# A change to a kernel

A Trainium2 kernel in Tile for eight cores. Each change is traced through the code before it is run; then its result is given, and at the end why.

## The inputs

From the reference program:

~~~python
kernel_name = 'mk_adj_resnorm_d4_adj_r2_913527'
~~~

The reference program's inputs, by name, type and shape, before any split over the cores:

~~~text
x: bfloat16 [128, 128, 128]
adj: bfloat16 [128, 128, 128]
L0_gnn_W_q: bfloat16 [128, 128]
L0_gnn_W_k: bfloat16 [128, 128]
L0_gnn_W_v: bfloat16 [128, 128]
L0_gnn_W_e: bfloat16 [8, 1]
L0_gnn_W_o: bfloat16 [128, 128]
L1_gnn_w_se: bfloat16 [3, 128]
L1_gnn_b_se: bfloat16 [3]
L1_gnn_conv1_w: bfloat16 [128, 128, 1]
L1_gnn_bn1_g: bfloat16 [128]
L1_gnn_bn1_b: bfloat16 [128]
L1_gnn_bn1_m: bfloat16 [128]
L1_gnn_bn1_v: bfloat16 [128]
L1_gnn_conv2_w: bfloat16 [128, 128, 17]
L1_gnn_bn2_g: bfloat16 [128]
L1_gnn_bn2_b: bfloat16 [128]
L1_gnn_bn2_m: bfloat16 [128]
L1_gnn_bn2_v: bfloat16 [128]
L1_gnn_w_msg: bfloat16 [128, 128]
L1_gnn_b_msg: bfloat16 [128]
L1_gnn_w_ih: bfloat16 [384, 256]
L1_gnn_b_ih: bfloat16 [384]
L1_gnn_w_hh: bfloat16 [384, 128]
L1_gnn_b_hh: bfloat16 [384]
L2_gnn_W_w: bfloat16 [128, 128]
L2_gnn_W_b: bfloat16 [128]
L2_gnn_a_w: bfloat16 [256]
L2_gnn_a_b: bfloat16 [1]
L3_gnn_W: bfloat16 [128, 128]
L3_gnn_a: bfloat16 [4, 64]
~~~

## The kernel

This version passes the check below. Parts that the changes do not touch are left out, as marked.

~~~python
from concourse import mybir
import concourse.bass as bass
BF = mybir.dt.bfloat16
F32 = mybir.dt.float32
AF = mybir.ActivationFunctionType
OP = mybir.AluOpType
NB = 16
G = 4
NG = NB // G
EPS = 1e-5
BUFS = {"mm": 3, "tr": 2, "S0": 1, "S1": 1, "S2": 1, "S3": 1}
SEED = 0
OFFS = (15.0, 10.0, 5.0, 0.0, 15.0)
def input_shard_spec():
    sh = (("core_a", "core_b", "hbm"), None, None)
    return {"x": sh, "adj": sh}
class Lazy:
    def __init__(self, pool, shape, dt, tag, bufs):
        self.pool, self.shape, self.dt, self.tag, self.bufs = pool, shape, dt, tag, bufs
        self.t = None
        self.writers, self.readers = [], []
        self.left = 0
        self.free = None
    def take(self):
        if self.t is None and self.tag == "tr":
            big, n = self.shape
            i = n[0] % self.bufs
            n[0] += 1
            self.t = big[:, 512 * i:512 * i + 512]
        elif self.t is None:
            kw = {} if self.bufs is None else {"bufs": self.bufs}
            self.t = self.pool.tile(self.shape, self.dt, name=self.tag, tag=self.tag, **kw)
    def __getitem__(self, k):
        return self.t[k]
class Op:
    __slots__ = ("g", "eng", "fn", "writes", "deps", "cols", "ready", "tiles", "end", "by", "tail", "n", "left", "succ",
                 "name")
class Plan:
    LAT, SAME = 0.16, 0.07
    def __init__(self):
        self.ops = []
        self.psum = None
    def op(self, g, eng, reads=(), writes=(), after=(), cols=0, ready=0.0, name=""):
        o = Op()
        o.g, o.eng, o.cols, o.ready, o.writes, o.name = g, eng, cols, ready, list(writes), name
        o.deps = {}
        for d, lat in after:
            o.deps[d] = lat
        for t in reads:
            for d in t.writers:
                o.deps.setdefault(d, None)
            t.readers.append(o)
        for t in writes:
            for d in t.writers:
                if 'P' in eng and 'P' in d.eng:
                    o.deps.setdefault(d, -1)
            t.writers.append(o)
        o.tiles = list({id(t): t for t in list(reads) + list(writes)}.values())
        o.n = len(self.ops)
        self.ops.append(o)
        def reg(fn):
            o.fn = fn
            return o
        return reg
    def prepare(self):
        for o in self.ops:
            o.succ, o.tail, o.by, o.end = [], 0.0, None, 0.0
            o.left = len(o.deps)
        for o in self.ops:
            for d in o.deps:
                d.succ.append(o)
        for o in reversed(self.ops):
            m = min(o.eng.values())
            o.tail = m + 0.15 + max([s.tail for s in o.succ], default=0.0)
        tl = {}
        for o in self.ops:
            for t in o.tiles:
                t.left = 0
                t.free = None
                tl[id(t)] = t
        for o in self.ops:
            for t in o.tiles:
                t.left += 1
        self.held = {}
    def schedule(self, offs, window, log=None):
        self.prepare()
        free = {e: 0.0 for e in "PVAGY"}
        tick, cnt = 3.413, {}
        def pe_rate(t):
            return 1.0 if cnt.get(int(t / tick) - 1, 0) >= 3060 else 1.625
        hist, queue = {}, {}
        for o in self.ops:
            for t in o.writes:
                t.avail, t.on, t.free, t.last = 0.0, t.bufs is None, None, 0.0
                if t.bufs is not None:
                    q = queue.setdefault((o.g, t.tag), [])
                    if t not in q:
                        q.append(t)
        def claims(o):
            new = [t for t in o.writes if not t.on]
            for t in list(new):
                if t.pool is self.psum:
                    for r in t.readers:
                        for w in r.writes:
                            if not w.on and w not in new:
                                new.append(w)
            seen = {}
            for t in new:
                q = queue[(o.g, t.tag)]
                k = seen.get(t.tag, 0)
                seen[t.tag] = k + 1
                if q[k] is not t:
                    return None
                h = hist.setdefault(t.tag, [])
# ... lines 115 to 118 left out
        def start_time(o, t, n):
            h = hist[t.tag]
            i = len(h) - t.bufs
            return h[i].free + self.LAT if i >= 0 else 0.0
        ready = [o for o in self.ops if o.left == 0]
        order = []
        while ready:
            cands = []
            for o in ready:
                new = claims(o)
                if new is None:
                    continue
                t0 = o.ready
                for t in o.writes:
                    t0 = max(t0, t.avail if t.on else start_time(o, t, 0))
                for e, dur in o.eng.items():
                    ts = t0
                    for d, lat in o.deps.items():
                        if lat is None:
                            lat = self.SAME if d.by == e else self.LAT
                        elif lat < 0:
                            lat = 0.0
                        ts = max(ts, d.end + lat)
                    s = max(ts, free[e])
                    if e == 'P':
                        dur = dur * pe_rate(s)
                    cands.append((s, s + dur, e, o, new))
            if not cands:
                raise RuntimeError("stuck", [(o.g, o.n, [(t.tag, t.on) for t in o.writes]) for o in ready])
            m = min(c[0] for c in cands)
            pick = min((c for c in cands if c[0] <= m + window),
                       key=lambda c: (-(c[3].tail + offs[c[3].g]), c[0], c[3].n))
            pick = min((c for c in cands if c[3] is pick[3]), key=lambda c: c[1])
            s, end, e, o, new = pick
            ready.remove(o)
            o.by, o.end = e, end
            free[e] = end
            if e == 'P':
                x = s
                while x < end - 1e-9:
                    k = int(x / tick + 1e-9)
                    y = min(end, (k + 1) * tick)
                    cnt[k] = cnt.get(k, 0) + o.cols * (y - x) / (end - s)
                    x = y
            for t in new:
                t.on = True
                t.avail = start_time(o, t, 0)
                hist[t.tag].append(t)
                queue[(o.g, t.tag)].pop(0)
            for t in o.tiles:
                t.left -= 1
                t.last = max(t.last, end)
                if t.left == 0:
                    t.free = t.last
# ... lines 173 to 176 left out
            order.append((o, new))
            if log is not None:
                log.append((s, end, e, o))
        if len(order) != len(self.ops):
            raise RuntimeError("stuck")
        return order, max(o.end for o in self.ops)
def pe(*parts):
    t = sum(c * max(0.025, n / 1950.0 + 0.004) for c, n, r in parts)
    w = sum(c * n * r / 128.0 for c, n, r in parts)
    return {'P': t}, w
def sl_(b):
    return slice(b * 128, (b + 1) * 128)
def build(tc, ins, outs, issue=True):
    nc = tc.nc
    V, S, P, T, SY = nc.vector, nc.scalar, nc.gpsimd, nc.tensor, nc.sync
    out = outs[0]
    EN = {'V': V, 'A': S, 'G': P}
    K = Plan()
    def bc(ap, shape):
        return ap.to_broadcast(shape)
    def cp(e, o, i):
        if e == 'A':
            S.copy(o, i)
        else:
            EN[e].tensor_copy(o, i)
# ... lines 202 to 205 left out
    ):
        K.psum = ps_
        def W(shape, tag, bufs, dt=BF):
            return Lazy(wk, shape, dt, tag, bufs)
        def mm(tag="mm"):
            return Lazy(ps_, [128, 512], F32, tag, BUFS[tag])
        trb, trn = ps_.tile([128, 1024], BF, name="trb"), [0]
        def tr():
            return Lazy(ps_, (trb, trn), BF, "tr", BUFS["tr"])
        def Cn(shape, name, dt=BF):
            return Lazy(cst, shape, dt, name, None)
        EV = {'V': .33, 'A': .49}
        EF = {'V': .60, 'A': .48}
        TT = {'V': .335, 'G': 1.11}
        X = [Cn([128, G, 128], f"X{g}") for g in range(NG)]
        A = [Cn([128, G, 128], f"A{g}") for g in range(NG)]
        SYT, ACT = [0.0], [0.0]
        def load(t, dst, src, q, when=None):
            c = SYT if q is SY else ACT
            c[0] += 0.38
            o = K.op(NG, {'Y' if q is SY else 'A': .38 if q is SY else .1}, [], [t], name="load")
            o(lambda e, q=q, dst=dst, src=src, t=t: q.dma_start(out=t[dst] if dst is not None else t[:], in_=src))
            t.writers[-1].ready = 0.0
            t.writers[-1].eng = {'Y' if q is SY else 'A': .38}
            return t
        def arrive(t):
            return t
        def ld(g):
            for tl, nm in ((X[g], "x"), (A[g], "adj")):
                load(tl, None, ins[nm][g * G:(g + 1) * G, :, :].rearrange("b n d -> n b d"), SY)
        def lw(name, shape, src, q):
            return load(Cn(shape, name), None, src, q)
# ... lines 238 to 240 left out
        wv = lw("wv", [128, 128], ins["L0_gnn_W_v"][:, :], S)
        we = lw("we", [128, 8], ins["L0_gnn_W_e"][:, :].rearrange("h o -> o h").to_broadcast([128, 8]), S)
        wo = lw("wo", [128, 128], ins["L0_gnn_W_o"][:, :], S)
        ld(1)
        vec = Cn([128, 128], "vec")
        K.op(NG, {'G': .15}, [], [vec])(lambda e: P.memset(vec[:], 0.0))
        k = 0
        for nm in ("bn1_g", "bn1_b", "bn1_m", "bn1_v", "bn2_g", "bn2_b", "bn2_m", "bn2_v"):
            load(vec, (slice(k, k + 1), slice(None)), ins["L1_gnn_" + nm][:].unsqueeze(0), SY)
            k += 1
        load(vec, (slice(8, 11), slice(None)), ins["L1_gnn_b_ih"][:].rearrange("(r p) -> r p", p=128), SY)
        load(vec, (slice(11, 14), slice(None)), ins["L1_gnn_b_hh"][:].rearrange("(r p) -> r p", p=128), SY)
        load(vec, (slice(14, 15), slice(None)), ins["L2_gnn_a_w"][128:256].unsqueeze(0), SY)
        load(vec, (slice(15, 16), slice(None)), ins["L2_gnn_W_b"][:].unsqueeze(0), SY)
        w1 = lw("w1", [128, 128], ins["L1_gnn_conv1_w"][:, :, :].rearrange("o i t -> o (i t)"), SY)
        w2 = lw("w2", [128, 128 * 17], ins["L1_gnn_conv2_w"][:, :, :].rearrange("o i t -> o (i t)"), SY)
        wse = Cn([128, 128], "wse")
        K.op(NG, {'G': .15}, [], [wse])(lambda e: P.memset(wse[:], 0.0))
        load(wse, (slice(0, 3), slice(None)), ins["L1_gnn_w_se"][:, :], SY)
        wms = lw("wms", [128, 128], ins["L1_gnn_w_msg"][:, :], SY)
        bmsg = lw("bmsg", [1, 128], ins["L1_gnn_b_msg"][:].unsqueeze(0), SY)
        wih = lw("wih", [128, 3, 256], ins["L1_gnn_w_ih"][:, :].rearrange("(r p) f -> p r f", p=128), SY)
        whh = lw("whh", [128, 3, 128], ins["L1_gnn_w_hh"][:, :].rearrange("(r p) f -> p r f", p=128), SY)
        ld(2)
        ww = lw("ww", [128, 128], ins["L2_gnn_W_w"][:, :], SY)
        w3 = lw("w3", [128, 128], ins["L3_gnn_W"][:, :], SY)
        a12 = Cn([128, 2], "a12")
        for h in range(4):
            for j in range(2):
                load(a12, (slice(32 * h, 32 * h + 32), slice(j, j + 1)),
                     ins["L3_gnn_a"][h, 32 * j:32 * j + 32].unsqueeze(1), SY)
        ld(3)
        loads = {id(o) for o in K.ops if o.name == "load"}
        I = Cn([128, 128], "I")
        @K.op(NG, {'V': .1}, [], [I])
        def _(e):
            V.memset(I[:], 0.0)
        @K.op(NG, {'G': .25}, [I], [I])
        def _(e):
            P.affine_select(out=I[:], in_=I[:], compare_op=OP.not_equal, fill=1.0, base=0,
                            pattern=[[-1, 128]], channel_multiplier=1)
        C, I3, Ih = Cn([128, 128], "C"), Cn([128, 128], "I3"), Cn([128, 128], "Ih")
        Iq = Cn([128, 2, 8, 16], "Iq")
        K.op(NG, {'V': .1}, [], [Iq])(lambda e: V.memset(Iq[:], 0.0))
        for p in range(2):
            @K.op(NG, {'V': .12}, [I, Iq], [Iq])
            def _(e, p=p):
                V.tensor_scalar(Iq[:, p, p::2, :], I[:].rearrange("p (h e) -> p h e", h=8)[:, p::2, :], 0.25, None, OP.mult)
        WI = [Cn([128, 4, 128], f"WI{i}") for i in range(2)]
        for h in range(8):
            @K.op(NG, {'V': .15}, [I, we], [WI[h // 4]])
            def _(e, h=h):
                V.tensor_scalar(WI[h // 4][:, h % 4, :], I[:], we[:, h:h + 1], None, OP.mult)
        K.op(NG, {'V': .12}, [I], [C])(lambda e: V.tensor_scalar(C[:], I[:], -1.0 / 128, None, OP.add))
        K.op(NG, {'V': .12}, [I], [I3])(lambda e: V.tensor_scalar(I3[:], I[:], 3.0, None, OP.mult))
        K.op(NG, {'V': .12}, [I], [Ih])(lambda e: V.tensor_scalar(Ih[:], I[:], 0.5, None, OP.mult))
        neg1, one1, mhalf = Cn([3, 512], "neg1"), Cn([1, 128], "one1"), Cn([128, 4], "mhalf", F32)
        K.op(NG, {'G': .3}, [], [neg1])(lambda e: P.memset(neg1[:], -1.0))
        K.op(NG, {'G': .1}, [], [one1])(lambda e: P.memset(one1[:], 1.0))
        K.op(NG, {'G': .1}, [], [mhalf])(lambda e: P.memset(mhalf[:], -0.5))
        wqk = Cn([128, 2, 128], "wqk")
        wkv = Cn([128, 2, 128], "wkv")
        woC = Cn([128, 128], "woC")
        pq = mm()
        t_, c_ = pe((2, 128, 128))
        @K.op(NG, t_, [wq, Iq], [pq], cols=c_)
        def _(e):
            for p in range(2):
                T.matmul(pq[:, sl_(p)], lhsT=wq[:], rhs=Iq[:, p].rearrange("p h e -> p (h e)"), start=True, stop=True)
        K.op(NG, {'V': .35, 'A': .3}, [pq], [wqk])(lambda e: cp(e, wqk[:].rearrange("p a b -> p (a b)"), pq[:, 0:256]))
        pk = mm()
        @K.op(NG, t_, [wkk, wv, I], [pk], cols=c_)
        def _(e):
            T.matmul(pk[:, 0:128], lhsT=wkk[:], rhs=I[:], start=True, stop=True)
            T.matmul(pk[:, 128:256], lhsT=wv[:], rhs=I[:], start=True, stop=True)
# ... lines 316 to 318 left out
        K.op(NG, t1_, [wo, C], [po_], cols=c1_)(
            lambda e: T.matmul(po_[:, 0:128], lhsT=wo[:], rhs=C[:], start=True, stop=True))
        K.op(NG, {'V': .2, 'A': .2}, [po_], [woC])(lambda e: cp(e, woC[:], po_[:, 0:128]))
        pv = tr()
        K.op(NG, t1_, [vec, I], [pv], cols=c1_)(lambda e: T.transpose(pv[:, 0:128], vec[:], I[:]))
        vc, vb = Cn([128, 16], "vc", F32), Cn([128, 16], "vb")
        K.op(NG, {'V': .15}, [pv], [vc])(lambda e: V.tensor_copy(vc[:], pv[:, 0:16]))
        K.op(NG, {'V': .15}, [pv], [vb])(lambda e: V.tensor_copy(vb[:], pv[:, 0:16]))
        sc, vv, bi, gb = (Cn([128, n], nm, F32) for n, nm in ((2, "sc"), (2, "vv"), (2, "bi"), (4, "gb")))
        K.op(NG, {'V': .1}, [vc], [vv])(lambda e: V.tensor_scalar(vv[:], vc[:, 3:8:4], EPS, None, OP.add))
        K.op(NG, {'G': .9}, [vv, mhalf], [vv])(lambda e: P.tensor_tensor(vv[:], vv[:], mhalf[:, 0:2], OP.pow))
        K.op(NG, {'V': .1}, [vc, vv], [sc])(lambda e: V.tensor_tensor(sc[:], vc[:, 0:5:4], vv[:], OP.mult))
        @K.op(NG, {'V': .25}, [vc, sc], [bi])
        def _(e):
            V.tensor_tensor(bi[:], vc[:, 2:7:4], sc[:], OP.mult)
            V.tensor_tensor(bi[:], vc[:, 1:6:4], bi[:], OP.subtract)
        @K.op(NG, {'V': .6}, [vc], [gb])
        def _(e):
            V.tensor_tensor(gb[:, 0:2], vc[:, 8:10], vc[:, 11:13], OP.add)
            V.tensor_scalar(gb[:, 0:2], gb[:, 0:2], 0.5, None, OP.mult)
            V.tensor_scalar(gb[:, 2:3], vc[:, 13:14], 0.5, None, OP.mult)
            V.tensor_tensor(gb[:, 3:4], vc[:, 10:11], gb[:, 2:3], OP.add)
        w1s, w2s = Cn([128, 128], "w1s"), Cn([128, 128, 17], "w2s")
        K.op(NG, {'V': .15}, [w1, sc], [w1s])(lambda e: V.tensor_scalar(w1s[:], w1[:], sc[:, 0:1], None, OP.mult))
        @K.op(NG, {'V': 1.0, 'A': 2.1}, [w2, sc], [w2s])
        def _(e):
            o, i = w2s[:].rearrange("p i t -> p (i t)"), w2[:]
            if e == 'A':
                S.activation(o, i, AF.Copy, scale=sc[:, 1:2])
            else:
                V.tensor_scalar(o, i, sc[:, 1:2], None, OP.mult)
# ... lines 350 to 352 left out
        def _(e):
            T.transpose(p1[:, 0:128], w1s[:], I[:])
            T.transpose(p1[:, 128:256], wse[:], I[:])
            T.transpose(p1[:, 256:384], wms[:], I[:])
        @K.op(NG, {'V': .45}, [p1], [w1T, wseT, wmT])
        def _(e):
            V.tensor_copy(w1T[:], p1[:, 0:128])
            V.tensor_copy(wseT[:], p1[:, 128:131])
            V.tensor_copy(wmT[:], p1[:, 256:384])
# ... lines 362 to 367 left out
            def _(e, q=q, n=n, pp=pp):
                for t in range(n):
                    T.transpose(pp[:, sl_(t)], w2s[:, :, 4 * q + t], I[:])
# ... lines 371 to 379 left out
            def _(e, four=four, pp=pp):
                for n, (kind, g_, c2) in enumerate(four):
                    src = wih[:, g_, sl_(c2)] if kind == "i" else whh[:, g_, :]
                    T.transpose(pp[:, sl_(n)], src, I[:])
# ... lines 384 to 393 left out
        def _(e):
            T.matmul(p4[:, 0:128], lhsT=whh[:, 2, :], rhs=Ih[:], start=True, stop=True)
            T.matmul(p4[:, 128:256], lhsT=ww[:], rhs=C[:], start=True, stop=True)
            T.matmul(p4[:, 256:257], lhsT=ww[:], rhs=vb[:, 14:15], start=True, stop=True)
        @K.op(NG, {'V': .4}, [p4], [wh2, wwC])
        def _(e):
            V.tensor_copy(wh2[:, 0, :], p4[:, 0:128])
            V.tensor_copy(wwC[:], p4[:, 128:257])
# ... lines 402 to 406 left out
        def _(e):
            V.memset(wbC[:], 0.0)
            V.tensor_copy(wbC[:, 0:128], p5[0:1, 0:128])
# ... lines 410 to 413 left out
            def _(e, h=h):
                V.tensor_copy(sel[32 * h:32 * h + 32, :, 32 * h], a12[32 * h:32 * h + 32, :])
        p6 = tr()
        K.op(NG, t1_, [w3, I], [p6], cols=128)(lambda e: T.transpose(p6[:, 0:128], w3[:], I[:]))
        K.op(NG, {'V': .15}, [p6], [w3T])(lambda e: V.tensor_copy(w3T[:], p6[:, 0:128]))
        p7 = mm()
        @K.op(NG, t_, [w3T, sel], [p7], cols=256)
        def _(e):
            for j in range(2):
                T.matmul(p7[:, sl_(j)], lhsT=w3T[:], rhs=sel[:, j, :], start=True, stop=True)
        wa, w3e = Cn([128, 2, 128], "wa"), Cn([128, 132], "w3e")
        K.op(NG, {'V': .35}, [p7], [wa])(lambda e: V.tensor_copy(wa[:].rearrange("p a b -> p (a b)"), p7[:, 0:256]))
        @K.op(NG, {'V': .3}, [w3, wa], [w3e])
        def _(e):
            V.tensor_copy(w3e[:, 0:128], w3[:])
            V.tensor_copy(w3e[:, 128:132], wa[:, 1, 0:128:32])
        h1p = [Cn([128, G, 144], f"h1p{i}") for i in range(NG)]
        for i in range(NG):
            K.op(NG, {'G': .5}, [], [h1p[i]])(lambda e, i=i: P.memset(h1p[i][:], 0.0))
        res = [Cn([128, G * 128], f"res{g}") for g in range(NG)]
        ev = [cst.tile([128, 8, G * 128], BF, name=f"ev{g}") for g in range(NG)]
        ov = out[:, :, :].rearrange("(r x b) (n t) d -> (b n) r x (t d)", r=8, b=2, t=2)
        ccs = []
        def group(g):
            def op(*a, **k):
                return K.op(g, *a, **k)
            def turn(x, tag, bufs):
                p = tr()
                @op(t4_, [x, I], [p], cols=c4_)
                def _(e):
                    for b in range(G):
                        T.transpose(p[:, sl_(b)], x[:, b, :], I[:])
                xt = W([128, 512], tag, bufs)
                op(EV, [p], [xt])(lambda e: cp(e, xt[:], p[:]))
                return xt
            def rstd(src, n, eps, tag):
                r = W([128, n], tag, 3, F32)
                t = W([128, n], tag + "t", 3, F32)
                op({'G': .16}, [src], [t])(lambda e: P.tensor_scalar(t[:], src[:], 1.0 / 128, eps, OP.mult, OP.add))
                op({'G': .98}, [t, mhalf], [r])(lambda e: P.tensor_tensor(r[:], t[:], mhalf[:, 0:n], OP.pow))
                return r
            def ln(y, eps, tag, psum):
                ss = W([128, G], "ss", 3, F32)
                junk = W([128, 128], "junk", 2)
                @op({'A': 1.0}, [y], [ss, junk])
                def _(e):
                    for b in range(G):
                        S.activation(junk[:], y[:, sl_(b)] if psum else y[:, b, :], AF.Square, accum_out=ss[:, b:b + 1])
                r = rstd(ss, G, eps, "lnr")
                xn = W([128, G, 128], tag, 3)
                @op({'V': .61 if psum else .34}, [y, r], [xn])
                def _(e):
                    yy = y[:].rearrange("p (b d) -> p b d", b=G) if psum else y[:]
                    V.tensor_tensor(xn[:], yy, bc(r[:].unsqueeze(2), [128, G, 128]), OP.mult)
                return xn
            x0T = turn(X[g], "x0T", 4)
            q, kT = W([128, 2, 512], "q", 2), W([128, 512], "kT", 2)
            tN, cN = pe((1, 512, 128))
            for p in range(3):
                ps = mm()
                wt, j = ((wqk, 0), (wqk, 1), (wkv, 0))[p]
                op(tN, [x0T, wt], [ps], cols=cN)(
                    lambda e, ps=ps, wt=wt, j=j: T.matmul(ps[:], lhsT=wt[:, j, :], rhs=x0T[:], start=True, stop=True))
                op(EF, [ps], [q if p < 2 else kT])(
                    lambda e, ps=ps, p=p: cp(e, q[:, p, :] if p < 2 else kT[:], ps[:]))
            aT = turn(A[g], "aT", 4)
            mne = W([128, G, 128], "mne", 2)
            op({'V': .32}, [aT], [mne])(
                lambda e: V.tensor_scalar(mne[:].rearrange("p b i -> p (b i)"), aT[:], 0.0, None, OP.not_equal))
            ps = mm()
            @op(t4_, [x0T, wkv], [ps], cols=c4_)
            def _(e, ps=ps):
                for b in range(G):
                    T.matmul(ps[:, sl_(b)], lhsT=x0T[:, sl_(b)], rhs=wkv[:, 1, :], start=True, stop=True)
            v = W([128, G * 8, 17], "v", 3)
            op({'G': .15}, [], [v])(lambda e: P.memset(v[:, :, 16:17], 1.0))
            op(EF, [ps], [v])(lambda e, ps=ps: cp(e, v[:, :, 0:16], ps[:].rearrange("p (h e) -> p h e", e=16)))
            O = W([128, G, 128], "O", 2)
            for bp in range(2):
                Ss = [Lazy(ps_, [128, 2, 2, 128], F32, f"S{r}", 1) for r in range(4)]
                E = [W([128, 2, 2, 128], f"E{r}", 2) for r in range(4)]
                tb, cb = pe((8, 256, 128))
                @op(tb, [A[g], WI[0], WI[1]], Ss, cols=cb)
                def _(e, bp=bp, Ss=Ss):
                    for bb in range(2):
                        for r in range(4):
                            T.matmul(Ss[r][:, bb], lhsT=A[g][:, bp * 2 + bb, :],
                                     rhs=WI[r // 2][:, 2 * (r % 2):2 * (r % 2) + 2, :],
                                     start=(bb == 0), stop=False, skip_group_check=True)
                @op({'P': .35}, [kT, q], Ss, cols=512)
                def _(e, bp=bp, Ss=Ss):
                    for bb in range(2):
                        b = bp * 2 + bb
                        for r in range(4):
                            s = slice(32 * r, 32 * r + 32)
                            T.matmul(Ss[r][:, bb], lhsT=kT[s, sl_(b)], rhs=q[s, :, sl_(b)],
                                     start=False, stop=(bb == 1), tile_position=(32 * r, 0), skip_group_check=True)
                E2 = [W([128, 2, 2, 128], f"Em{r}", 2) for r in range(4)]
                for r in range(4):
                    op({'A': .48}, [Ss[r]], [E[r]])(lambda e, r=r, E=E, Ss=Ss: S.activation(E[r][:], Ss[r][:], AF.Exp))
                    @op({'V': .36, 'G': 1.11}, [E[r], mne], [E2[r]])
                    def _(e, bp=bp, r=r, E=E, E2=E2):
                        EN[e].tensor_tensor(E2[r][:], E[r][:],
                                            bc(mne[:, 2 * bp:2 * bp + 2, :].unsqueeze(2), [128, 2, 2, 128]), OP.mult)
                po = mm()
                for r in range(4):
                    ta, ca = pe((4, 17, 128))
                    @op(ta, [E2[r], v], [po], cols=ca)
                    def _(e, bp=bp, r=r, E2=E2, po=po):
                        for bb in range(2):
                            for hh in range(2):
                                c = (bb * 8 + 2 * r + hh) * 17
                                T.matmul(po[:, c:c + 17], lhsT=E2[r][:, bb, hh, :],
                                         rhs=v[:, (bp * 2 + bb) * 8 + 2 * r + hh, :], start=True, stop=True)
                rd = W([128, 16], "rd", 2, F32)
                @op({'V': .55}, [po], [O, rd])
                def _(e, bp=bp, po=po, rd=rd):
                    po3 = po[:, 0:272].rearrange("p (h e) -> p h e", e=17)
                    V.reciprocal(rd[:], po3[:, :, 16])
                    V.tensor_tensor(O[:, 2 * bp:2 * bp + 2, :].rearrange("p b (h e) -> p (b h) e", e=16), po3[:, :, 0:16],
                                    bc(rd[:].unsqueeze(2), [128, 16, 16]), OP.mult)
            OT = turn(O, "OT", 2)
            y = mm(YT[0])
            @op(pe((8, 128, 128))[0], [OT, woC, x0T, C], [y], cols=1024)
            def _(e, y=y):
                for b in range(G):
                    T.matmul(y[:, sl_(b)], lhsT=OT[:, sl_(b)], rhs=woC[:], start=True, stop=False)
                    T.matmul(y[:, sl_(b)], lhsT=x0T[:, sl_(b)], rhs=C[:], start=False, stop=True)
# ... lines 542 to 548 left out
            def _(e, ps=ps):
                o, i = h1[:, :, 8:136], ps[:].rearrange("p (b n) -> p b n", b=G)
                if e == 'A':
                    S.activation(o, i, AF.Relu, bias=bi[:, 0:1])
                else:
                    V.tensor_scalar(o, i, bi[:, 0:1], 0.0, OP.add, OP.max)
# ... lines 555 to 563 left out
            def _(e, ps=ps):
                T.matmul(ps[:].rearrange("p (b d) -> p b d", b=G), lhsT=one1[:],
                         rhs=bc(bmsg[:].unsqueeze(1), [1, G, 128]), start=True, stop=False)
                for b in range(G):
                    T.matmul(ps[:, sl_(b)], lhsT=x1T[:, sl_(b)], rhs=wmT[:], start=False, stop=(b == G - 1))
            msg = W([128, 512], "msg", 2)
            @op({'V': .60, 'A': .48}, [ps], [msg])
            def _(e, ps=ps):
                if e == 'A':
                    S.activation(msg[:], ps[:], AF.Relu)
                else:
                    V.tensor_scalar(msg[:], ps[:], 0.0, None, OP.max)
            pe_ = mm()
            @op(pe((1, 512, 3), (8, 128, 3))[0], [neg1, s1, s2], [pe_], cols=36)
            def _(e):
                T.matmul(pe_[:], lhsT=neg1[:, 0:128], rhs=s2[:], start=True, stop=False)
                for b in range(G):
                    T.matmul(pe_[:, sl_(b)], lhsT=s1[:, sl_(b)], rhs=s1[:, sl_(b)], start=False, stop=False)
                    T.matmul(pe_[:, sl_(b)], lhsT=s2[:, sl_(b)], rhs=neg1[:, 0:128], start=False, stop=(b == G - 1))
# ... lines 583 to 591 left out
                def _(e, qd=qd, n=n):
                    for t in range(n):
                        T.matmul(pc[:].rearrange("p (b n) -> p b n", b=G), lhsT=w2T[qd][:, t, :],
                                 rhs=h1[:, :, 4 * qd + t:4 * qd + t + 128], start=False, stop=(qd == 4))
            ps = mm()
            @op(t4_, [msg, AT], [ps], cols=c4_)
            def _(e, ps=ps):
                for b in range(G):
                    T.matmul(ps[:, sl_(b)], lhsT=msg[:, sl_(b)], rhs=AT[:, sl_(b)], start=True, stop=True)
# ... lines 601 to 604 left out
            def _(e):
                if e == 'A':
                    S.activation(cT[:], pc[:], AF.Relu, bias=bi[:, 1:2])
                else:
                    V.tensor_scalar(cT[:], pc[:], bi[:, 1:2], 0.0, OP.add, OP.max)
            def gate(k, more=None):
# ... lines 611 to 614 left out
                op(tN, [nT, m_], [p], cols=cN)(
                    lambda e: T.matmul(p[:], lhsT=m_[:, mi, :], rhs=nT[:], start=False, stop=False))
                op(tN, [x1T, h_], [p], cols=cN)(
                    lambda e: T.matmul(p[:], lhsT=h_[:, hi, :], rhs=x1T[:], start=False, stop=(more is None)))
                if more is not None:
                    op(tN, [more, I], [p], cols=cN)(
                        lambda e: T.matmul(p[:], lhsT=I[:], rhs=more[:], start=False, stop=True))
                return p
            def tanh(p, o, b, **kw):
                op({'A': .57}, [p, gb], [o])(
                    lambda e: S.activation(o[:], p[:], AF.Tanh, bias=gb[:, b:b + 1], **kw))
            trr, t1, tz, n_, u, w_ = (W([128, 512], nm, 2) for nm in ("trr", "t1", "tz", "n_", "u", "w_"))
            pr = gate(0)
            tanh(pr, trr, 0, scale=0.5)
            ph = mm()
            op(tN, [x1T, wh2], [ph], cols=cN)(
                lambda e: T.matmul(ph[:], lhsT=wh2[:, 0, :], rhs=x1T[:], start=True, stop=True))
            op({'V': .66}, [ph, gb, trr], [t1])(
                lambda e: V.scalar_tensor_tensor(t1[:], ph[:], gb[:, 2:3], trr[:], OP.add, OP.mult))
            pn = gate(2, t1)
            tanh(pn, n_, 3)
            pz = gate(1)
            tanh(pz, tz, 1, scale=0.5)
            op(TT, [x1T, n_], [u])(lambda e: EN[e].tensor_tensor(u[:], x1T[:], n_[:], OP.subtract))
            op(TT, [u, tz], [w_])(lambda e: EN[e].tensor_tensor(w_[:], u[:], tz[:], OP.mult))
            y = mm(YT[1])
            @op(pe((12, 128, 128))[0], [x1T, I3, n_, w_, C], [y], cols=1536)
            def _(e, y=y):
                for b in range(G):
                    T.matmul(y[:, sl_(b)], lhsT=x1T[:, sl_(b)], rhs=I3[:], start=True, stop=False)
                    T.matmul(y[:, sl_(b)], lhsT=n_[:, sl_(b)], rhs=C[:], start=False, stop=False)
                    T.matmul(y[:, sl_(b)], lhsT=w_[:, sl_(b)], rhs=C[:], start=False, stop=True)
            x2 = ln(y, 4 * EPS, "x2", True)
            x2T = turn(x2, "x2T", 2)
            y = W([128, G, 128], "y2", 2)
            hgs = []
            for bp in range(2):
                ps = mm()
                @op(pe((2, 129, 1), (2, 129, 128))[0], [one1, wbC, x2T, wwC], [ps], cols=260)
                def _(e, bp=bp, ps=ps):
                    for bb in range(2):
                        d = ps[:, 129 * bb:129 * bb + 129]
                        T.matmul(d, lhsT=one1[:], rhs=wbC[:], start=True, stop=False)
                        T.matmul(d, lhsT=x2T[:, sl_(bp * 2 + bb)], rhs=wwC[:], start=False, stop=True)
                hg, gj = W([128, 2, 129], "hg", 4), W([128, 2], "gj", 4, F32)
                hgs.append(hg)
                op({'A': .15}, [ps], [gj])(lambda e, ps=ps, gj=gj: S.activation(
                    gj[:], ps[:, 0:258].rearrange("p (b e) -> p b e", b=2)[:, :, 128], AF.Exp))
                @op({'V': .42}, [ps, gj], [hg])
                def _(e, ps=ps, gj=gj, hg=hg):
                    p3 = ps[:, 0:258].rearrange("p (b e) -> p b e", b=2)
                    V.tensor_tensor(hg[:, :, 0:128], p3[:, :, 0:128], bc(gj[:].unsqueeze(2), [128, 2, 128]), OP.mult)
                    V.tensor_copy(hg[:, :, 128], gj[:])
            for bp in range(2):
                ps = mm()
                @op(pe((2, 129, 128))[0], [aT, hgs[bp]], [ps], cols=258)
                def _(e, bp=bp, ps=ps, hg=hgs[bp]):
                    for bb in range(2):
                        T.matmul(ps[:, 129 * bb:129 * bb + 129], lhsT=aT[:, sl_(bp * 2 + bb)], rhs=hg[:, bb, :],
                                 start=True, stop=True)
                rd, nu = W([128, 2], "rd2", 2, F32), W([128, 2, 128], "nu", 2)
                @op({'V': .50}, [ps], [rd, nu])
                def _(e, ps=ps, rd=rd, nu=nu):
                    p3 = ps[:, 0:258].rearrange("p (b e) -> p b e", b=2)
                    V.reciprocal(rd[:], p3[:, :, 128])
                    V.tensor_tensor(nu[:], p3[:, :, 0:128], bc(rd[:].unsqueeze(2), [128, 2, 128]), OP.mult)
                op({'V': .2, 'G': .6}, [nu, x2], [y])(
                    lambda e, bp=bp, nu=nu, y=y: EN[e].tensor_tensor(y[:, 2 * bp:2 * bp + 2, :], nu[:],
                                                                x2[:, 2 * bp:2 * bp + 2, :], OP.add))
            x3 = ln(y, EPS, "x3", False)
            x3T = turn(x3, "x3T", 2)
            m01 = W([128, G, 128], "m01", 2)
            op({'V': .32}, [aT], [m01])(
                lambda e: V.tensor_scalar(m01[:].rearrange("p b i -> p (b i)"), aT[:], 0.0, None, OP.is_gt))
            GT = []
            for k in range(2):
                t = W([128, 512], f"GT{k}", 2)
                ps = mm()
                op(tN, [x3T, wa], [ps], cols=cN)(
                    lambda e, ps=ps, k=k: T.matmul(ps[:], lhsT=wa[:, k, :], rhs=x3T[:], start=True, stop=True))
                op({'A': .48}, [ps], [t])(lambda e, ps=ps, t=t: S.activation(t[:], ps[:], AF.Exp, scale=0.8))
                GT.append(t)
            v3s = []
            for bp in range(2):
                ps = mm()
                @op(pe((2, 132, 128))[0], [x3T, w3e], [ps], cols=264)
                def _(e, bp=bp, ps=ps):
                    for bb in range(2):
                        T.matmul(ps[:, 132 * bb:132 * bb + 132], lhsT=x3T[:, sl_(bp * 2 + bb)], rhs=w3e[:],
                                 start=True, stop=True)
                F2, v3 = W([128, 2, 4], "F2", 4, F32), W([128, 8, 33], "v3", 4)
                v3s.append(v3)
                op({'A': .15}, [ps], [F2])(lambda e, ps=ps, F2=F2: S.activation(
                    F2[:], ps[:, 0:264].rearrange("p (b e) -> p b e", b=2)[:, :, 128:132], AF.Exp, scale=0.2))
                @op({'V': .6}, [ps, F2], [v3])
                def _(e, ps=ps, F2=F2, v3=v3):
                    p3 = ps[:, 0:264].rearrange("p (b e) -> p b e", b=2)
                    for bb in range(2):
                        V.tensor_tensor(v3[:, 4 * bb:4 * bb + 4, 0:32], p3[:, bb, 0:128].rearrange("p (h e) -> p h e", e=32),
                                        bc(F2[:, bb, :].unsqueeze(2), [128, 4, 32]), OP.mult)
                    V.tensor_copy(v3[:, :, 32], F2[:].rearrange("p b h -> p (b h)"))
            pM = [Lazy(ps_, [128, G * 128], F32, f"S{h}", 1) for h in range(4)]
            @op({'P': .4}, GT, pM, cols=16)
            def _(e):
                for b in range(G):
                    for h in range(4):
                        T.matmul(pM[h][:, sl_(b)], lhsT=GT[1][32 * h:32 * h + 1, sl_(b)],
                                 rhs=GT[0][32 * h:32 * h + 1, sl_(b)], start=True, stop=True, tile_position=(32 * h, 0))
            M = [W([128, G, 128], f"E{h}", 2) for h in range(4)]
            for h in range(4):
                op({'V': .66}, [pM[h], m01], [M[h]])(
                    lambda e, h=h: V.scalar_tensor_tensor(M[h][:].rearrange("p b i -> p (b i)"), pM[h][:], 1.0,
                                                          m01[:].rearrange("p b i -> p (b i)"), OP.max, OP.mult))
            for bp in range(2):
                px = mm()
                @op({'P': .15}, [x3T, I], [px], cols=128)
                def _(e, bp=bp, px=px):
                    for par in range(2):
                        for bb in range(2):
                            b = bp * 2 + bb
                            T.matmul(px[64 * bb:64 * bb + 64, sl_(par)], lhsT=x3T[:, b * 128 + par:(b + 1) * 128:2],
                                     rhs=I[:], start=True, stop=True, tile_position=(0, 64 * bb))
                xs = W([128, 2, 128], "xs", 4)
                op({'V': .35, 'A': .3}, [px], [xs])(
                    lambda e, px=px, xs=xs: cp(e, xs[:].rearrange("p r d -> p (r d)"), px[:, 0:256]))
                po = mm()
                for h in range(4):
                    @op({'P': .07}, [M[h], v3s[bp]], [po], cols=66)
                    def _(e, bp=bp, po=po, h=h, v3=v3s[bp]):
                        for par in range(2):
                            for bb in range(2):
                                c = (par * 4 + h) * 33
                                T.matmul(po[64 * bb:64 * bb + 64, c:c + 33], lhsT=M[h][:, bp * 2 + bb, par::2],
                                         rhs=v3[:, bb * 4 + h, :], start=True, stop=True, tile_position=(0, 64 * bb))
                rd, y3 = W([128, 8], "rd3", 2, F32), W([128, 2, 128], "y3", 2)
                @op({'V': .5}, [po], [rd, y3])
                def _(e, po=po, rd=rd, y3=y3):
                    po3 = po[:, 0:264].rearrange("p (h e) -> p h e", e=33)
                    V.reciprocal(rd[:], po3[:, :, 32])
                    V.tensor_tensor(y3[:].rearrange("p r (h e) -> p (r h) e", e=32), po3[:, :, 0:32],
                                    bc(rd[:].unsqueeze(2), [128, 8, 32]), OP.mult)
                yb = W([128, 2, 128], "yb", 2)
                op({'V': .2}, [y3, xs], [yb])(
                    lambda e, y3=y3, xs=xs, yb=yb: V.tensor_tensor(yb[:], y3[:], xs[:], OP.add))
                ag, vr = W([128, 2, 2], "ag", 2, F32), W([128, 2], "vr", 2, F32)
                st = W([128, 2, 6], "st", 2, F32)
                @op({'V': .75}, [yb], [ag, st])
                def _(e, yb=yb, ag=ag, st=st):
                    for b in range(2):
                        V.bn_stats(st[:, b, :], yb[:, b, :])
                    for b in range(2):
                        V.bn_aggr(ag[:, b, :], st[:, b, :])
                t, rs = W([128, 2], "ft", 2, F32), W([128, 2], "fr", 2, F32)
                op({'G': .16}, [ag], [t])(
                    lambda e, t=t, ag=ag: P.tensor_scalar(t[:], ag[:, :, 1], 1.0, EPS, OP.mult, OP.add))
                op({'G': .9}, [t, mhalf], [rs])(
                    lambda e, t=t, rs=rs: P.tensor_tensor(rs[:], t[:], mhalf[:, 0:2], OP.pow))
                @op({'V': .45}, [yb, ag, rs], [res[g]])
                def _(e, bp=bp, yb=yb, ag=ag, rs=rs):
                    for b in range(2):
                        V.tensor_scalar(res[g][:, sl_(2 * bp + b)], yb[:, b, :], ag[:, b, 0:1], rs[:, b:b + 1],
                                        OP.subtract, OP.mult)
            @op({'G': .4}, [res[g]], [], name="send")
            def snd(e):
                cc = ccs[0]
                inc = cc.remote_dma_broadcast_einops(ev[g][:], res[g][:], remote_sem=cc.sems[g],
                                                     repeat="R p f -> S p R f")
                cc.wait_inc(cc.sems[g], inc, acquire=[ev[g][:]])
            @op({'Y': .8}, [], [], after=[(snd, 5.0)], name="store")
            def _(e):
                for bp in range(2):
                    SY.dma_start(out=ov[:, :, 2 * g + bp, :], in_=ev[g][:, :, bp * 256:(bp + 1) * 256])
        for g in range(NG):
            group(g)
        for o in K.ops:
            for d in list(o.deps):
                if id(d) in loads and o.deps[d] is None and id(o) not in loads:
                    o.deps[d] = 2.2
        if not issue:
            return K
        order, _ = K.schedule(OFFS, WINDOW)
        with tc.collective(replica_groups=[list(range(8))], shared_outs=[e[:] for e in ev], sems=NG) as cc:
            ccs.append(cc)
            for o, new in order:
                for t in list(o.writes) + new:
                    t.take()
                o.fn(o.by)
        return K
YT = ("S0", "S1", "S3")
WINDOW = 0.0
def kernel(tc, ins, outs):
    build(tc, ins, outs)
~~~

## The check

Each version is built for the chip and then run in the instruction-level simulator with its race detector on. The run must end, and the outputs must be finite and agree with the reference within bounds. A version can fail by a data race, a semaphore race, a deadlock, NaN or inf, wrong values, a read of memory that it has not written, or a refusal by the build. The simulator fills memory that was never written with NaN and refuses most reads of bytes that still belong to an earlier tile. Tile gives a tile its slot at its first write; tiles of one tag take their slots in the order in which the code first writes them, while other ready work may be reordered; a deadlock over slots is found when the kernel is built.

## Change 1, to the kernel above

~~~diff
--- before.py
+++ after.py
@@ -82,7 +82,7 @@
             for t in o.tiles:
                 t.left += 1
         self.held = {}
-    def schedule(self, offs, window, log=None):
+    def schedule(self, offs, window, log=None, force={}, pri={}):
         self.prepare()
         free = {e: 0.0 for e in "PVAGY"}
         tick, cnt = 3.413, {}
@@ -131,7 +131,8 @@
                 t0 = o.ready
                 for t in o.writes:
                     t0 = max(t0, t.avail if t.on else start_time(o, t, 0))
-                for e, dur in o.eng.items():
+                eng = o.eng if o.n not in force else {force[o.n]: o.eng[force[o.n]]}
+                for e, dur in eng.items():
                     ts = t0
                     for d, lat in o.deps.items():
                         if lat is None:
@@ -147,7 +148,7 @@
                 raise RuntimeError("stuck", [(o.g, o.n, [(t.tag, t.on) for t in o.writes]) for o in ready])
             m = min(c[0] for c in cands)
             pick = min((c for c in cands if c[0] <= m + window),
-                       key=lambda c: (-(c[3].tail + offs[c[3].g]), c[0], c[3].n))
+                       key=lambda c: (-(c[3].tail + offs[c[3].g] + pri.get(c[3].n, 0.0)), c[0], c[3].n))
             pick = min((c for c in cands if c[3] is pick[3]), key=lambda c: c[1])
             s, end, e, o, new = pick
             ready.remove(o)
@@ -286,15 +287,23 @@
             @K.op(NG, {'V': .12}, [I, Iq], [Iq])
             def _(e, p=p):
                 V.tensor_scalar(Iq[:, p, p::2, :], I[:].rearrange("p (h e) -> p h e", h=8)[:, p::2, :], 0.25, None, OP.mult)
+        wef = Cn([128, 8], "wef", F32)
+        K.op(NG, {'G': .15}, [we], [wef])(lambda e: P.tensor_copy(wef[:], we[:]))
         WI = [Cn([128, 4, 128], f"WI{i}") for i in range(2)]
         for h in range(8):
-            @K.op(NG, {'V': .15}, [I, we], [WI[h // 4]])
+            @K.op(NG, {'V': .15, 'A': .25}, [I, wef], [WI[h // 4]])
             def _(e, h=h):
-                V.tensor_scalar(WI[h // 4][:, h % 4, :], I[:], we[:, h:h + 1], None, OP.mult)
-        K.op(NG, {'V': .12}, [I], [C])(lambda e: V.tensor_scalar(C[:], I[:], -1.0 / 128, None, OP.add))
-        K.op(NG, {'V': .12}, [I], [I3])(lambda e: V.tensor_scalar(I3[:], I[:], 3.0, None, OP.mult))
-        K.op(NG, {'V': .12}, [I], [Ih])(lambda e: V.tensor_scalar(Ih[:], I[:], 0.5, None, OP.mult))
+                o = WI[h // 4][:, h % 4, :]
+                if e == 'A':
+                    S.activation(o, I[:], AF.Copy, scale=wef[:, h:h + 1])
+                else:
+                    V.tensor_scalar(o, I[:], wef[:, h:h + 1], None, OP.mult)
+        K.op(NG, {'V': .12, 'G': .25}, [I], [C])(lambda e: EN[e].tensor_scalar(C[:], I[:], -1.0 / 128, None, OP.add))
+        K.op(NG, {'V': .12, 'G': .25}, [I], [I3])(lambda e: EN[e].tensor_scalar(I3[:], I[:], 3.0, None, OP.mult))
+        K.op(NG, {'V': .12, 'G': .25}, [I], [Ih])(lambda e: EN[e].tensor_scalar(Ih[:], I[:], 0.5, None, OP.mult))
         neg1, one1, mhalf = Cn([3, 512], "neg1"), Cn([1, 128], "one1"), Cn([128, 4], "mhalf", F32)
+        neg = Cn([128, 1], "neg", F32)
+        K.op(NG, {'G': .1}, [], [neg])(lambda e: P.memset(neg[:], -1.0))
         K.op(NG, {'G': .3}, [], [neg1])(lambda e: P.memset(neg1[:], -1.0))
         K.op(NG, {'G': .1}, [], [one1])(lambda e: P.memset(one1[:], 1.0))
         K.op(NG, {'G': .1}, [], [mhalf])(lambda e: P.memset(mhalf[:], -0.5))
@@ -478,8 +487,8 @@
                     lambda e, ps=ps, p=p: cp(e, q[:, p, :] if p < 2 else kT[:], ps[:]))
             aT = turn(A[g], "aT", 4)
             mne = W([128, G, 128], "mne", 2)
-            op({'V': .32}, [aT], [mne])(
-                lambda e: V.tensor_scalar(mne[:].rearrange("p b i -> p (b i)"), aT[:], 0.0, None, OP.not_equal))
+            op({'V': .32, 'G': 1.1}, [aT], [mne])(
+                lambda e: EN[e].tensor_scalar(mne[:].rearrange("p b i -> p (b i)"), aT[:], 0.0, None, OP.not_equal))
             ps = mm()
             @op(t4_, [x0T, wkv], [ps], cols=c4_)
             def _(e, ps=ps):
@@ -660,11 +669,15 @@
                 hgs.append(hg)
                 op({'A': .15}, [ps], [gj])(lambda e, ps=ps, gj=gj: S.activation(
                     gj[:], ps[:, 0:258].rearrange("p (b e) -> p b e", b=2)[:, :, 128], AF.Exp))
-                @op({'V': .42}, [ps, gj], [hg])
+                op({'G': .12}, [gj], [hg])(lambda e, gj=gj, hg=hg: P.tensor_copy(hg[:, :, 128], gj[:]))
+                @op({'V': .36, 'A': .52}, [ps, gj], [hg])
                 def _(e, ps=ps, gj=gj, hg=hg):
                     p3 = ps[:, 0:258].rearrange("p (b e) -> p b e", b=2)
-                    V.tensor_tensor(hg[:, :, 0:128], p3[:, :, 0:128], bc(gj[:].unsqueeze(2), [128, 2, 128]), OP.mult)
-                    V.tensor_copy(hg[:, :, 128], gj[:])
+                    if e == 'A':
+                        for bb in range(2):
+                            S.activation(hg[:, bb, 0:128], p3[:, bb, 0:128], AF.Copy, scale=gj[:, bb:bb + 1])
+                    else:
+                        V.tensor_tensor(hg[:, :, 0:128], p3[:, :, 0:128], bc(gj[:].unsqueeze(2), [128, 2, 128]), OP.mult)
             for bp in range(2):
                 ps = mm()
                 @op(pe((2, 129, 128))[0], [aT, hgs[bp]], [ps], cols=258)
@@ -672,20 +685,19 @@
                     for bb in range(2):
                         T.matmul(ps[:, 129 * bb:129 * bb + 129], lhsT=aT[:, sl_(bp * 2 + bb)], rhs=hg[:, bb, :],
                                  start=True, stop=True)
-                rd, nu = W([128, 2], "rd2", 2, F32), W([128, 2, 128], "nu", 2)
-                @op({'V': .50}, [ps], [rd, nu])
-                def _(e, ps=ps, rd=rd, nu=nu):
+                rd = W([128, 2], "rd2", 2, F32)
+                @op({'V': .66}, [ps, x2], [rd, y])
+                def _(e, bp=bp, ps=ps, rd=rd, y=y):
                     p3 = ps[:, 0:258].rearrange("p (b e) -> p b e", b=2)
                     V.reciprocal(rd[:], p3[:, :, 128])
-                    V.tensor_tensor(nu[:], p3[:, :, 0:128], bc(rd[:].unsqueeze(2), [128, 2, 128]), OP.mult)
-                op({'V': .2, 'G': .6}, [nu, x2], [y])(
-                    lambda e, bp=bp, nu=nu, y=y: EN[e].tensor_tensor(y[:, 2 * bp:2 * bp + 2, :], nu[:],
-                                                                x2[:, 2 * bp:2 * bp + 2, :], OP.add))
+                    for bb in range(2):
+                        b = bp * 2 + bb
+                        V.scalar_tensor_tensor(y[:, b, :], p3[:, bb, 0:128], rd[:, bb:bb + 1], x2[:, b, :], OP.mult, OP.add)
             x3 = ln(y, EPS, "x3", False)
             x3T = turn(x3, "x3T", 2)
             m01 = W([128, G, 128], "m01", 2)
-            op({'V': .32}, [aT], [m01])(
-                lambda e: V.tensor_scalar(m01[:].rearrange("p b i -> p (b i)"), aT[:], 0.0, None, OP.is_gt))
+            op({'V': .32, 'G': 1.1}, [aT], [m01])(
+                lambda e: EN[e].tensor_scalar(m01[:].rearrange("p b i -> p (b i)"), aT[:], 0.0, None, OP.is_gt))
             GT = []
             for k in range(2):
                 t = W([128, 512], f"GT{k}", 2)
@@ -706,13 +718,14 @@
                 v3s.append(v3)
                 op({'A': .15}, [ps], [F2])(lambda e, ps=ps, F2=F2: S.activation(
                     F2[:], ps[:, 0:264].rearrange("p (b e) -> p b e", b=2)[:, :, 128:132], AF.Exp, scale=0.2))
-                @op({'V': .6}, [ps, F2], [v3])
+                op({'G': .12}, [F2], [v3])(
+                    lambda e, F2=F2, v3=v3: P.tensor_copy(v3[:, :, 32], F2[:].rearrange("p b h -> p (b h)")))
+                @op({'V': .54}, [ps, F2], [v3])
                 def _(e, ps=ps, F2=F2, v3=v3):
                     p3 = ps[:, 0:264].rearrange("p (b e) -> p b e", b=2)
                     for bb in range(2):
                         V.tensor_tensor(v3[:, 4 * bb:4 * bb + 4, 0:32], p3[:, bb, 0:128].rearrange("p (h e) -> p h e", e=32),
                                         bc(F2[:, bb, :].unsqueeze(2), [128, 4, 32]), OP.mult)
-                    V.tensor_copy(v3[:, :, 32], F2[:].rearrange("p b h -> p (b h)"))
             pM = [Lazy(ps_, [128, G * 128], F32, f"S{h}", 1) for h in range(4)]
             @op({'P': .4}, GT, pM, cols=16)
             def _(e):
@@ -721,10 +734,18 @@
                         T.matmul(pM[h][:, sl_(b)], lhsT=GT[1][32 * h:32 * h + 1, sl_(b)],
                                  rhs=GT[0][32 * h:32 * h + 1, sl_(b)], start=True, stop=True, tile_position=(32 * h, 0))
             M = [W([128, G, 128], f"E{h}", 2) for h in range(4)]
+            fl = "p b i -> p (b i)"
             for h in range(4):
-                op({'V': .66}, [pM[h], m01], [M[h]])(
-                    lambda e, h=h: V.scalar_tensor_tensor(M[h][:].rearrange("p b i -> p (b i)"), pM[h][:], 1.0,
-                                                          m01[:].rearrange("p b i -> p (b i)"), OP.max, OP.mult))
+                if h < HV:
+                    op({'V': .66}, [pM[h], m01], [M[h]])(
+                        lambda e, h=h: V.scalar_tensor_tensor(M[h][:].rearrange(fl), pM[h][:], 1.0, m01[:].rearrange(fl),
+                                                              OP.max, OP.mult))
+                else:
+                    R = W([128, G, 128], f"R{h}", 2)
+                    op({'A': .57}, [pM[h], neg], [R])(
+                        lambda e, h=h, R=R: S.activation(R[:].rearrange(fl), pM[h][:], AF.Relu, bias=neg[:, 0:1]))
+                    op(TT, [R, m01], [M[h]])(
+                        lambda e, h=h, R=R: EN[e].tensor_tensor(M[h][:], R[:], m01[:], OP.mult))
             for bp in range(2):
                 px = mm()
                 @op({'P': .15}, [x3T, I], [px], cols=128)
@@ -738,7 +759,7 @@
                 op({'V': .35, 'A': .3}, [px], [xs])(
                     lambda e, px=px, xs=xs: cp(e, xs[:].rearrange("p r d -> p (r d)"), px[:, 0:256]))
                 po = mm()
-                for h in range(4):
+                for h in range(HV):
                     @op({'P': .07}, [M[h], v3s[bp]], [po], cols=66)
                     def _(e, bp=bp, po=po, h=h, v3=v3s[bp]):
                         for par in range(2):
@@ -746,6 +767,22 @@
                                 c = (par * 4 + h) * 33
                                 T.matmul(po[64 * bb:64 * bb + 64, c:c + 33], lhsT=M[h][:, bp * 2 + bb, par::2],
                                          rhs=v3[:, bb * 4 + h, :], start=True, stop=True, tile_position=(0, 64 * bb))
+                @op({'P': .3}, M[HV:] + [m01, v3s[bp]], [po], cols=400)
+                def _(e, bp=bp, po=po, v3=v3s[bp]):
+                    for par in range(2):
+                        for h in range(HV - 1, 4):
+                            for bb in range(2):
+                                b, o = bp * 2 + bb, po[64 * bb:64 * bb + 64]
+                                tp = (0, 64 * bb)
+                                if h < HV:
+                                    c = (par * 4 + HV) * 33
+                                    T.matmul(o[:, c:c + 33 * (4 - HV)], lhsT=m01[:, b, par::2],
+                                             rhs=v3[:, bb * 4 + HV:bb * 4 + 4, :], start=True, stop=False,
+                                             tile_position=tp, skip_group_check=True)
+                                else:
+                                    c = (par * 4 + h) * 33
+                                    T.matmul(o[:, c:c + 33], lhsT=M[h][:, b, par::2], rhs=v3[:, bb * 4 + h, :],
+                                             start=False, stop=(h == 3), tile_position=tp, skip_group_check=True)
                 rd, y3 = W([128, 8], "rd3", 2, F32), W([128, 2, 128], "y3", 2)
                 @op({'V': .5}, [po], [rd, y3])
                 def _(e, po=po, rd=rd, y3=y3):
@@ -802,5 +839,6 @@
         return K
 YT = ("S0", "S1", "S3")
 WINDOW = 0.0
+HV = 2
 def kernel(tc, ins, outs):
     build(tc, ins, outs)
~~~

### Trace

1. The diff in order.
 - `schedule` gains `force={}` and `pri={}`; the loop takes `eng`, and the key adds `pri.get`.
 - New `wef` [128,8] F32, copied from `we` on Pool; `WI` writes take it as scale, on V or A.
 - `C`, `I3`, `Ih` may go to Pool. New `neg` [128,1] F32 holds -1.
 - `mne` and `m01` may go to Pool.
 - `hg` is split: column 128 on Pool, columns 0..127 on V or A.
 - `nu` goes; `y` (tag y2) is written from PSUM by `scalar_tensor_tensor`.
 - `v3` is split: column 32 on Pool.
 - `M[2]`, `M[3]` go through new tags R2, R3 (bufs 2, 1024 bytes per partition each).
 - `po` gets per-head matmuls for h=0,1 and one joint op for h=2,3 that also multiplies `m01`.
 - `HV = 2`.

2. Scheduler. `K.schedule(OFFS, WINDOW)` passes neither new argument, so `o.n not in force` is always true and `pri.get` gives 0.0. The choice rule is unaltered, and the empty dictionaries are never mutated in the printed lines.

3. `wef`. The op reads `we`, so it depends on the load, and Tile orders the Pool copy after the DMA. Each of the eight `WI` ops reads `wef`. `S.activation(..., AF.Copy, scale=wef[:, h:h+1])` has the form already used for `w2s` with F32 `sc`. Heads 0..3 write disjoint 128-element slices of `WI[0]`, 4..7 of `WI[1]`, and the attention matmul depends on all writers. The values are the bf16 ones, widened. Closed.

4. Pool operands. `C`, `I3`, `Ih`, `mne`, `m01` read `I` or `aT`, which are SBUF tiles: `turn` copies the PSUM transpose into `xt` before returning. The Trainium skill's PSUM page says GpSimd cannot touch PSUM. `gj`, `F2`, `wef`, `R` and `m01` are SBUF as well, so no new Pool operand breaks that. Comparison ops on Pool's `tensor_scalar` are not separately listed by the skill; no printed line shows a refusal.

5. `hg`. Does the following matmul see both halves? `K.op` appends both ops to `hg.writers`, and the matmul reads `hgs[bp]`, so it depends on both; Tile tracks the two producers of the tile. Pool writes element 128 of each 129-element row, V or A writes 0..127: bytes 256..257 against 0..255 for bb=0. The elements are disjoint. On A the loop runs bb=0 and bb=1 with `scale=gj[:, bb:bb+1]`, the same product as the broadcast. In `v3`, column 32 of eight rows against columns 0..31: disjoint and complete, 8*33 elements.

6. `y`. For bp=0, b=0,1; for bp=1, b=2,3: all four slices are written before `ln(y, ...)`, whose op depends on both writers. `scalar_tensor_tensor` has `p3[:, bb, 0:128]` in PSUM, `rd[:, bb:bb+1]` F32 in SBUF and `x2` in SBUF: one PSUM tensor input, as the rule asks. The result is ps*rd + x2, formerly `nu` + `x2` with one rounding more. `rd` is written by `reciprocal` just ahead on the same engine; the VectorE page warns that this read needs a semaphore, which Tile emits from the tracked dependency.

7. Claims and slots for `y`. `claims` adds the unclaimed writes of a PSUM tile's readers, so `y` is now claimed with the first aggregation `ps`. One `y` per group and two slots remain; the bp=1 op finds it on. A later claim waits for the free time two places back. Part of `claims` is left out; the printed part holds no cycle here, because `ps` is not taken without `y`.

8. Slots for `M[2]`, `M[3]`. Pool tags E2/E3 are shared with attention's `E`. Formerly they were claimed with `pM`; now `pM[2]`'s reader writes `R`, so R2 is claimed with the bank and `M[2]` later. Can `po` be held by head 0 while `M[2]` waits for an E2 slot? Yes in principle: an E2 slot frees after an `Em2` product, whose slot frees after a matmul into another `mm` bank. A closed ring by this path needs all three `mm` slots and both E2 slots held at the same moment. `M[2]` becomes ready around the time heads 0 and 1 do, and groups run staggered under `offs`. The order is computed by the partly hidden scheduler; printed lines make this possible but do not force it. A stuck order would raise at build.

9. Algebra of heads 2 and 3. Formerly M = max(pM,1)*m01. Now R = Relu(pM-1), M = R*m01, and max(p,1)*m01 = M + m01. The joint op sums `m01` times v3 and M times v3, column 32 included, so numerator and denominator agree. `neg` is F32 -1, memset on Pool and listed in the reads.

10. PSUM bits in `po`. Loop: par=0, h=1 is the `m01` turn (`h < HV`): c=(0+2)*33=66, columns 66..131, bb=0 on partitions 0..63 and bb=1 on 64..127, `start=True`. h=2: columns 66..98, `start=False`, bits set, adds. h=3: columns 99..131, adds. par=1: `m01` at c=198..263, `start=True`, which clears the whole bank's bits for its two quadrants; par=0 is already complete and data stays. Then h=2 at 198..230 and h=3 at 231..263 add. Does a head 0 or 1 matmul land in between? It has `start=True`; the `'P' in eng` rule makes the joint op depend on both earlier writers, and bits needed are set afterwards anyway.

11. Could par=1's `m01` matmul overtake par=0's M matmuls, clearing their bits? The PSUM page says matmuls start and complete in program order, and Tile keeps queue order between two TensorE writes in one bank of a tensor. All have K=128 in row tile 0, so the row-tile exception does not apply. Closed by that order.

12. Shapes: lhsT `m01[:, b, par::2]` is [128,64], rhs `v3[:, 4*bb+2:4*bb+4, :]` is [128,2,33], output [64,66]. Free sizes agree at 66 while ranks differ; the Trainium skill does not say whether a builder compares ranks, and the contiguous slice gives the same element order. Reads reach column 263, all written: 0..65 and 132..197 by heads 0,1, the rest here.

13. Open groups at the read: `stop` is set on h=3 only. The checks are skipped, `last_mm` has no hardware effect, and the V read waits for the joint op's last matmul. `mm` data cannot leak in, since each column range begins with `start=True`.

14. Space: R2 and R3 add 4096 bytes per partition, `wef` and `neg` 36; `nu` returns 1024. The growth is about 3 KiB.

15. Weighing: no printed line yields a race, a wrong value or an unwritten read. The riskiest new access is the `start=False` accumulation of `M[2]`, `M[3]` onto `m01`'s product, closed by same-bank TensorE queue order. What remains is the possible slot ring of step 8 and the rank difference of step 12, neither certain. The forecast is a pass.

Verdict before the run: it passes the check (chance of passing: 74 in 100).

### Result

The version was refused by the build.

~~~text
AssertionError: tensor_scalar on nc.gpsimd: op0=not_equal and op1=bypass must each be one of bypass, add, subtract, mult, max, min, is_equal, is_gt, is_ge, is_le, is_lt, the Pool engine's TENSOR_SCALAR op set (neuron-cc: NCC_IXCG966 "Instruction engine check failed (Pool)"; a bit-vector op pair is a Vector-engine-only form there, NCC_IBIR766). not_equal and the bit-vector ops run on nc.vector.tensor_scalar; divide, pow, mod and abs_max on neither engine's tensor_scalar
~~~

## Trying a fix

The message refuses a `tensor_scalar` on `nc.gpsimd` with op0=not_equal and op1=bypass: `bypass` is in the Pool set, `not_equal` is not. The change set this off where `mne` gained `'G': 1.1` and `EN[e].tensor_scalar(..., aT[:], 0.0, None, OP.not_equal)`. Once the scheduler picks 'G' for a group, `EN[e]` is Pool and the build stops. Step 4 checked that the operands are in SBUF but left the operator open. A repair that keeps the new choice of engine has to give the same 0/1 mask with operators from the Pool set. Testing `is_equal` with 0.0 twice does so: (x == 0) == 0 is 1 exactly where x is not 0. `is_gt` would differ for negative entries, and a Vector-only `mne` would drop the new choice of engine. The other new Pool `tensor_scalar` calls use `add`, `mult` and `is_gt`, all listed; the `affine_select` is another instruction.

~~~diff
--- before.py
+++ after.py
@@ -489,5 +489,5 @@
             mne = W([128, G, 128], "mne", 2)
             op({'V': .32, 'G': 1.1}, [aT], [mne])(
-                lambda e: EN[e].tensor_scalar(mne[:].rearrange("p b i -> p (b i)"), aT[:], 0.0, None, OP.not_equal))
+                lambda e: EN[e].tensor_scalar(mne[:].rearrange("p b i -> p (b i)"), aT[:], 0.0, 0.0, OP.is_equal, OP.is_equal))
             ps = mm()
             @op(t4_, [x0T, wkv], [ps], cols=c4_)
~~~

Both operators are in the list of the message, and the mask is exactly 0 or 1 in bf16 on either engine. Durations, operands and dependencies are unchanged, so the schedule and the space stay as they were. The refusal may have hidden a later fault: the `m01` matmul writes a [64,66] output from a [128,2,33] operand, and the slots of `M[2]` and `M[3]` could close a ring. Neither is certain, so a pass is the likelier result. Chance of passing: 77 in 100.

The patched version passed the check.

The patched version passed, so the build takes `is_equal` in both places. Durations and dependencies are as in the failing version, whose build met `mne` on Pool, so Pool still gets that op. The patch cures the fault for the check and adds no order; both engine choices stay. Which groups use each engine is not shown, and the patched version was not run on a chip.

## Why change 1 failed

On Pool, both ALU ops of a `tensor_scalar` must come from that engine's own set, and an entry `'G'` in the engine dictionary is enough for the scheduler to issue the op there. The rule comes from the build's message. Before the change the dictionary of `mne` held only `'V'` and its lambda called `V.tensor_scalar`, so this comparison could not reach Pool.

On a chip. The build refuses this version, so no program exists and nothing reaches a chip.

The trace in hindsight. Step 4 failed. It checked the memory of the operands, then closed on "no printed line shows a refusal". It treated `not_equal` and `is_gt` as one class. The printed code gave a hint, not a proof: in its printed lines the kernel before the change offers Pool only `mult` and `add` in `tensor_scalar`, while both comparisons were Vector only; `OP.not_equal` on Pool stood only in `affine_select`, another instruction. The exact set had to be known beforehand. Step 15 then left the place out of its remaining risks.

Step 8's slot ring and step 12's rank difference did not stop the patched version, which keeps the code of both; step 8 never showed a ring. Step 14 is sound for what it adds up, before any padding of the small tiles: 4096 + 36 - 1024 = 3108 bytes, with R2 and R3 at two slots of 1024 bytes each and `nu` at two of 512.

To carry over. When a change adds Pool as an engine choice for an existing `tensor_scalar`, check each ALU op against Pool's own set: `is_gt` is in it, `not_equal` is not. A candidate in the engine dictionary counts as a possible issue.
